# A change to a kernel

A Trainium2 kernel in raw Bass. Each change is traced through the code before it is run; then its result is given, and at the end why.

## The inputs

From the reference program:

~~~python
kernel_name = 'mk_decoder_preln_d2_seqx_r4_165c09'
~~~

The reference program's inputs, by name, type and shape:

~~~text
x: float32 [16, 128, 256]
ctx_1024: float32 [16, 128, 256]
itok_Bx1xSx1_0_63: int32 [16, 1, 128, 1]
mask_BxSxS2_bf0: bool [16, 128, 128]
L0_attn_qk: float32 [256, 256]
L0_attn_ov: float32 [256, 256]
L0_xattn_Wq: float32 [256, 256]
L0_xattn_bq: float32 [256]
L0_xattn_Wk: float32 [256, 256]
L0_xattn_bk: float32 [256]
L0_xattn_Wv: float32 [256, 256]
L0_xattn_bv: float32 [256]
L0_ffn_w_router: float32 [256, 16]
L0_ffn_b_router: float32 [16]
L0_ffn_w1: float32 [1024, 256]
L0_ffn_b1: float32 [1024]
L0_ffn_w2: float32 [256, 1024]
L0_ffn_b2: float32 [256]
L1_attn_w_qkv: float32 [768, 256]
L1_attn_b_qkv: float32 [768]
L1_attn_w_o: float32 [256, 256]
L1_attn_b_o: float32 [256]
L1_xattn_ln_q_w: float32 [256]
L1_xattn_ln_q_b: float32 [256]
L1_xattn_w_q: float32 [256, 256]
L1_xattn_b_q: float32 [256]
L1_xattn_ln_k_w: float32 [256]
L1_xattn_ln_k_b: float32 [256]
L1_xattn_w_k: float32 [256, 256]
L1_xattn_b_k: float32 [256]
L1_xattn_ln_v_w: float32 [256]
L1_xattn_ln_v_b: float32 [256]
L1_xattn_w_v: float32 [256, 256]
L1_xattn_b_v: float32 [256]
L1_xattn_ln_o_w: float32 [256]
L1_xattn_ln_o_b: float32 [256]
L1_xattn_w_o: float32 [256, 256]
L1_xattn_b_o: float32 [256]
L1_ffn_gate_weight: float32 [8, 256]
L1_ffn_w_gate: float32 [8, 128, 256]
L1_ffn_w_up: float32 [8, 128, 256]
L1_ffn_w_down: float32 [8, 256, 128]
L1_ffn_ws_gate: float32 [256, 256]
L1_ffn_ws_up: float32 [256, 256]
L1_ffn_ws_down: float32 [256, 256]
~~~

## The kernel

This version passes the check below. Parts that the changes do not touch are left out, as marked.

~~~python
from contextlib import ExitStack
import numpy as np
import concourse.bass as bass
from concourse import mybir
P = 128
F32 = mybir.dt.float32
BF16 = mybir.dt.bfloat16
F16 = mybir.dt.float16
U8 = mybir.dt.uint8
I32 = mybir.dt.int32
ALU = mybir.AluOpType
ACT = mybir.ActivationFunctionType
AX = mybir.AxisListType
B, S, D = 16, 128, 256
C = D // P
H, DH = 16, 16
PAIRS = B // 2
T = 2 * S
NB, BLOCK, TOPB = 16, 64, 4
FF = NB * BLOCK // P
E, EI, SHI = 8, 128, 256
SH = SHI // P
TOPE = 2
ROUTE_SCALE = 2.5
EPS = 1e-5
NEG = -1.0e30
VEC = {}
# ... lines 28 to 30 left out
NVEC = sum(n for _, n in VEC.values())
ROWS = {}
# ... lines 33 to 35 left out
NROW = sum(n for _, n in ROWS.values())
def program(nc, x, ctxT, ctx, tokq, tokk, mask, ident, causal, expand, vec, rows, lnb,
# ... lines 38 to 40 left out
    with stack:
        def sb(name, shape, dt=F32):
            return stack.enter_context(nc.sbuf_tensor(name, shape, dt))
        def sem(name):
            return stack.enter_context(nc.semaphore(name))
        X = sb("X", [P, B, D])
        idn = sb("idn", [P, P])
        idnb = sb("idnb", [P, P], BF16)
# ... lines 49 to 58 left out
        mb1 = sb("mb1", [P, B, S], BF16)
# ... lines 60 to 71 left out
        def V(name, c=0):
            o = VEC[name][0] + c
            return vecs[:, o:o + 1]
        def R(name):
            o, n = ROWS[name]
            return rws[:, o:o + n]
# ... lines 78 to 83 left out
        xnT = [sb(f"xnT{r}", [P, C, T]) for r in two]
        names = ["pj0", "pj1", "sc0", "sc1", "tp0", "tp1", "ov0", "ov1"]
        bank = {n: stack.enter_context(nc.psum_tensor(n, [P, 512], F32)) for n in names}
        filled = {n: sem(f"filled_{n}") for n in names}
        drained = {n: sem(f"drained_{n}") for n in names}
        used = dict.fromkeys(names, 0)
        qT = [sb(f"qT{r}", [P, C, T]) for r in two]
# ... lines 91 to 117 left out
        hdT = sb("hdT", [P, C, T])
# ... lines 119 to 147 left out
        def sems(names):
            return [sem(n) for n in names.split()]
# ... lines 150 to 176 left out
        def least(n):
            return max(n, 0) if isinstance(n, int) else n
        def past(n):
            return n + 1
        count_reg = {}
        def apart(eng, n):
            if isinstance(n, int):
                return max(n, 0)
            if eng not in count_reg:
                count_reg[eng] = stack.enter_context(eng.register("count"))
            eng.reg_mov(count_reg[eng], n)
            eng.wait_ge(s_const, 64)
            return count_reg[eng]
        def steps(eng, body):
            body(0, 0)
            with eng.Fori(1, PAIRS - 2, 2) as t:
                body(t, 1)
                body(t + 1, 0)
            body(PAIRS - 1, 1)
        def on(t, lo, hi):
            return not isinstance(t, int) or lo <= t <= hi
        PJ_BEFORE = [(1, 1), (2, 2), (2, 1), (2, 2), (3, 4), (1, 1)]
        PJ_AFTER = [(0, 0), (0, 0), (0, 0), (1, 1), (1, 1), (0, 0)]
        PJ_AFTER_D = [(0, 0), (0, 0), (0, 0), (1, 0), (1, 0), (0, 0)]
        PJ_FOLD = 2
        def pj_base(f, b, after=PJ_AFTER):
            n = sum(PAIRS * (PJ_BEFORE[g][b] + after[g][b]) for g in range(f))
            return n + PJ_FOLD * (f >= 3)
        def pj_before(f, b, p, i, after=PJ_AFTER):
            n = pj_base(f, b, after) + PJ_BEFORE[f][b] * p + i
            if isinstance(p, int) and p == 0 and f > 0:
                n -= after[f - 1][b]
            if (f, b, i) == (4, 0, 2):
                return n + after[f][b] * (max(p - 1, 0) if isinstance(p, int) else p - 1)
            return n + after[f][b] * (max(p - 2, 0) if isinstance(p, int) else p - 2)
        def pj_after(f, b, p, i, after=PJ_AFTER):
            n = pj_base(f, b, after) + after[f][b] * p + i
            if isinstance(p, int) and p == PAIRS - 1:
                n += PJ_BEFORE[f + 1][b] if after is PJ_AFTER or (f, b) != (4, 1) else 0
            if (f, b) == (4, 0) and (not isinstance(p, int) or p + 3 <= PAIRS):
                n -= 1
            return n + PJ_BEFORE[f][b] * (min(p + 3, PAIRS) if isinstance(p, int) else p + 3)
        def dr_before(f, b, p, i):
            return pj_before(f, b, p, i, PJ_AFTER_D)
        def dr_step(f, b, p):
            done = p - 1 if not isinstance(p, int) else max(p - 1, 0)
            return pj_base(f, b, PJ_AFTER_D) + PJ_BEFORE[f][b] * (p + 1) + PJ_AFTER_D[f][b] * done
        def dr_after(f, b, p, i):
            return pj_after(f, b, p, i, PJ_AFTER_D)
        PER_PAIR = {"sc0": [1, 4, 2, 4, 4, 5], "sc1": [0, 4, 2, 4, 4, 5],
                    "tp0": [1, 4, 2, 4, 4, 5], "tp1": [1, 4, 2, 4, 4, 5],
                    "ov0": [0, 1, 0, 1, 1, 0], "ov1": [0, 1, 0, 1, 1, 0]}
        def use(f, name, p, i=0):
            return PAIRS * sum(PER_PAIR[name][:f]) + PER_PAIR[name][f] * p + i
        ATT = {1: 0, 3: 1, 4: 2}
        def group(f, p, n):
            return PAIRS * 8 * ATT[f] + 8 * p + n
        def head(g, i):
            return 8 * (i // 2) + 2 * g + i % 2
        def pair(f, p):
            return PAIRS * f + p
        def att(f, p):
            return PAIRS * ATT[f] + p
        def landed(p, r):
            return 8 * p + 16 - 8 * r
        def xadds(f, n):
            return PAIRS * (f - 2) + n
        block = stack.enter_context(nc.Block())
        def xp(p):
            return X[:, bass.ds(2 * p, 2), :]
        def xs(p, j):
            return X[:, bass.ds(2 * p + j, 1), :].rearrange("p o d -> p (o d)")
        def heads(ap):
            return ap.rearrange("p (h d) -> p h d", h=H)
        def over(ap, n):
            return ap.unsqueeze(1).to_broadcast([P, n, ap.shape[1]])
        def along(ap, n):
            return ap.unsqueeze(2).to_broadcast([P, ap.shape[1], n])
        def four(name):
            return bank[name][:, :].rearrange("p (a s) -> p a s", a=4)
        @block.sync
        def _(sp):
# ... lines 259 to 279 left out
            with sp.Fori(2, PAIRS - 1, 2) as p:
                for r in two:
                    sp.wait_ge(filled["pj1"], pj_before(1, 1, p + r - 2, 0) + 1)
                    sp.dma_start(cT[r][:], ctxT[:, :, bass.ds((p + r) * T, T)]).then_inc(s_ct[r], 16)
            for r in two:
# ... lines 285 to 295 left out
        def _(pe):
            mm = nc.tensor.matmul
            def turn(f, p, r):
                pe.wait_ge(xn_done, pair(f, p) + 1)
                pe.wait_ge(drained["pj0"], least(dr_before(f, 0, p, 0)))
                turn_pair("pj0", xn[r])
            def turn_pair(name, src):
                for c in range(C):
                    for j in two:
                        o = c * T + j * S
                        last = nc.tensor.transpose(bank[name][:, o:o + S], src[:, j, c * P:(c + 1) * P], idn[:])
                last.then_inc(filled[name], 1)
            def across(name, w, act, col=0):
                for o in range(C):
                    for c in range(C):
                        last = mm(bank[name][:, o * T:(o + 1) * T], w[:, c, col + o * P:col + (o + 1) * P],
                                  act[:, c, :], start=c == 0, stop=c == C - 1)
                last.then_inc(filled[name], 1)
            def along_tokens(name, act, w, n=D, col=0):
                for j in two:
                    for c in range(C):
                        last = mm(bank[name][:, j * n:(j + 1) * n], act[:, c, j * S:(j + 1) * S],
                                  w[:, c, col:col + n], start=c == 0, stop=c == C - 1)
                last.then_inc(filled[name], 1)
            def body0(t, r):
# ... lines 321 to 327 left out
                if on(t, 0, PAIRS - 1):
                    pe.wait_ge(drained["pj1"], dr_before(0, 1, t, 0) + 1)
                    pe.wait_ge(drained["sc0"], least(use(0, "sc0", t)))
                    for j in two:
                        s = slice(j * S, (j + 1) * S)
# ... lines 333 to 336 left out
                if on(t, 1, PAIRS):
                    p = t - 1
                    pe.wait_ge(drained["tp0"], use(0, "tp0", p) + 1)
                    for c in range(C):
                        for j in two:
# ... lines 342 to 347 left out
                if on(t, 1, PAIRS):
                    pe.wait_ge(drained["tp1"], use(0, "tp1", p) + 1)
                    pe.wait_ge(x_ready[0], past(p))
                    along_tokens("ov0", cnT[q], Wov)
                if on(t, -1, PAIRS - 2):
                    p = t + 1
                    pe.wait_ge(drained["pj0"], dr_before(0, 0, p, 0) + 1)
                    pe.wait_ge(drained["pj1"], least(dr_before(0, 1, p, 0)))
                    across("pj1", Wqk, xnT[q])
            def scores(f, p, r, n, masks):
                name, j, g = f"sc{n % 2}", n // 4, n % 4
                pe.wait_ge(drained[name], least(use(f, name, p, n // 2)))
                if masks is not None:
                    mm(bank[name][:, :], idnb[:],
                       masks[:, bass.ds(2 * p + j, 1), :].to_broadcast([P, 4, S]), start=True, stop=False,
                       skip_group_check=True)
                rows32 = slice(32 * g, 32 * g + 32)
                for c in range(C):
                    last = mm(bank[name][:, c * T:(c + 1) * T], qT[r][rows32, c, j * S:(j + 1) * S],
                              kM[r][rows32, c, j, :, :], start=masks is None, stop=True,
                              skip_group_check=True)
                last.then_inc(filled[name], 1)
            def turn_probs(f, p, n):
                name = f"tp{n % 2}"
                pe.wait_ge(drained[f"sc{n % 2}"], use(f, f"sc{n % 2}", p, n // 2) + 1)
                pe.wait_ge(drained[name], least(use(f, name, p, n // 2)))
                for i in range(4):
                    last = nc.tensor.transpose(bank[name][:, i * S:(i + 1) * S], pr[n % 2][:, i, :], idn[:])
                last.then_inc(filled[name], 1)
            def probs_times_values(f, p, r, n):
                j, g = n // 4, n % 4
                pe.wait_ge(drained[f"tp{n % 2}"], use(f, f"tp{n % 2}", p, n // 2) + 1)
                if g == 0 and isinstance(p, int) and p == 0 and j == 0 and f != 4:
                    pe.wait_ge(x_ready[f - 1], past(PAIRS))
                if n == 0:
# ... lines 383 to 392 left out
                last.then_inc(pv_done, 1)
            def attention(f, masks, before, after, qkv, first={}, first_after={}):
                def body(t, r):
                    q = 1 - r
                    for n in range(8):
                        if n in first and on(t, -1, PAIRS - 2):
                            first[n](t + 1, q)
                        if n in first_after and on(t, 1, PAIRS):
                            first_after[n](t - 1, q)
                        if on(t, 0, PAIRS - 1):
                            if n == 0:
                                qkv(t)
                            scores(f, t, r, n, masks)
                        if n >= 2 and on(t, 0, PAIRS - 1):
                            turn_probs(f, t, n - 2)
                        if n < 2 and on(t, 1, PAIRS):
                            turn_probs(f, t - 1, n + 6)
                        if n >= 4 and on(t, 0, PAIRS - 1):
                            probs_times_values(f, t, r, n - 4)
                        if n < 4 and on(t, 1, PAIRS):
                            probs_times_values(f, t - 1, q, n + 4)
                        if n in before and on(t, -1, PAIRS - 2):
                            before[n](t + 1, q)
                        if n in after and on(t, 1, PAIRS):
                            after[n](t - 1, q)
                return body
            def project_q1(p, r):
                pe.wait_ge(drained["pj1"], least(dr_before(1, 1, p, 1)))
                across("pj1", Wq0, xnT[r])
            def project_k1(p, r):
                pe.wait_ge(s_ct[r], landed(p, r))
                pe.wait_ge(drained["pj0"], dr_before(1, 0, p, 0) + 1)
                across("pj0", Wk0, cT[r])
            def project_v1(p, r):
                pe.wait_ge(drained["pj1"], least(dr_before(1, 1, p, 0)))
                along_tokens("pj1", cT[r], Wv0)
            def ready1(p):
                for b in two:
                    pe.wait_ge(drained[f"pj{b}"], least(dr_step(1, b, p)))
            body1 = attention(1, mb0, {2: lambda p, r: turn(1, p, r), 3: project_k1, 4: project_v1, 6: project_q1},
                      {}, ready1)
            def second(p, r, j):
                if j == 0:
                    pe.wait_ge(drained["tp1"], use(2, "tp1", p, 1) + 1)
                    pe.wait_ge(x_ready[2], past(p))
                for d in range(FF):
                    last = mm(bank["ov0"][:, j * D:(j + 1) * D], hT[r][:, d, j * S:(j + 1) * S],
                              W2[:, d, :], start=d == 0, stop=d == FF - 1)
                if j == 1:
                    last.then_inc(filled["ov0"], 1)
            def body2(t, r):
# ... lines 444 to 450 left out
                        last = nc.tensor.transpose(bank["pj0"][:, j * S:(j + 1) * S], nm[:, j, :], idn[:])
# ... lines 452 to 456 left out
                for c in range(FF):
# ... lines 458 to 464 left out
                    if on(t, 0, PAIRS - 1):
                        name = ("sc0", "sc1", "tp0", "tp1")[c % 4]
                        pe.wait_ge(drained[name], use(2, name, t, c // 4))
                        mm(bank[name][:, 0:T], expb[:, c * P:(c + 1) * P], nmT[r][:, :], start=True, stop=False)
                        for d in range(C):
# ... lines 470 to 472 left out
            def project_q3(p, r):
                pe.wait_ge(drained["pj1"], least(dr_before(3, 1, p, 1)))
                across("pj1", Wqkv, xnT[r], 0)
            def project_k3(p, r):
                pe.wait_ge(drained["pj0"], least(dr_before(3, 0, p, 1)))
                across("pj0", Wqkv, xnT[r], D)
            def project_v3(p, r):
                pe.wait_ge(drained["pj0"], dr_before(3, 0, p, 0) + 1)
                pe.wait_ge(drained["pj1"], least(dr_before(3, 1, p, 0)))
                pe.wait_ge(x_ready[3], least(past(p - 2)))
                along_tokens("pj1", xnT[r], Wqkv, D, 2 * D)
            def turn_heads3(p, r):
                for j in two:
                    pe.wait_ge(drained[f"ov{j}"], use(3, f"ov{j}", p) + 1)
                pe.wait_ge(drained["pj0"], least(dr_after(3, 0, p, 0)))
                turn_pair("pj0", hd[r])
            def project_out3(p, r):
                pe.wait_ge(drained["pj0"], dr_after(3, 0, p, 0) + 1)
                pe.wait_ge(drained["pj1"], least(dr_after(3, 1, p, 0)))
                pe.wait_ge(x_ready[3], past(p))
                along_tokens("pj1", hdT, Wo1)
            def ready3(p):
                for b in two:
                    pe.wait_ge(drained[f"pj{b}"], least(dr_step(3, b, p)))
            body3 = attention(3, None, {2: lambda p, r: turn(3, p, r), 3: project_k3, 4: project_v3, 6: project_q3},
                      {7: project_out3}, ready3, {}, {7: turn_heads3})
            def turn_context(p, r):
                pe.wait_ge(cn_done, p + 1)
                pe.wait_ge(drained["pj1"], least(dr_before(4, 1, p, 0)))
                pe.wait_ge(x_ready[4], least(past(p - 2)))
                turn_pair("pj1", cn[r])
            def project_k4(p, r):
                pe.wait_ge(drained["pj1"], dr_before(4, 1, p, 0) + 1)
                along_tokens("pj1", cnT[r], Wx[:, 1])
            def project_q4(p, r):
                pe.wait_ge(drained["pj0"], dr_before(4, 0, p, 0) + 1)
                along_tokens("pj0", xnT[r], Wx[:, 0])
            def project_v4(p, r):
                turn(4, p, r)
                pe.wait_ge(drained["pj1"], least(dr_before(4, 1, p, 2)))
                along_tokens("pj1", cnT[r], Wx[:, 2])
            def turn_k(p, r):
                pe.wait_ge(ro_done, p + 1)
                pe.wait_ge(drained["pj1"], least(dr_before(4, 1, p, 3)))
                turn_pair("pj1", ro[:, 1])
            def turn_q(p, r):
                pe.wait_ge(roq_done, p + 1)
                pe.wait_ge(drained["pj0"], least(dr_before(4, 0, p, 2)))
                turn_pair("pj0", ro[:, 0])
            def turn_heads4(p, r):
                pe.wait_ge(hn_done, p + 1)
                pe.wait_ge(drained["pj0"], least(dr_after(4, 0, p, 0)))
                turn_pair("pj0", hn)
            def project_out4(p, r):
                pe.wait_ge(drained["pj0"], dr_after(4, 0, p, 0) + 1)
                pe.wait_ge(drained["pj1"], least(dr_after(4, 1, p, 0)))
                pe.wait_ge(x_ready[4], past(p))
                along_tokens("pj1", hdT, Wx[:, 3])
            def ready4(p):
                for b in two:
                    pe.wait_ge(drained[f"pj{b}"], least(dr_step(4, b, p)))
            body4 = attention(4, mb1, {2: project_k4, 3: project_v4, 4: project_q4, 5: turn_k},
                      {6: turn_heads4, 7: project_out4}, ready4, {2: turn_context, 7: turn_q})
            def up(t, r, e):
                name = f"sc{e % 2}"
                if isinstance(t, int) and t == 0 and e < 2:
                    pe.wait_ge(drained[name], least(use(5, name, 0)))
                else:
                    pe.wait_ge(hm_done, least(10 * t + e - 1))
                for i, w in enumerate((Wgate, Wup) if e < E else (Wsg, Wsu)):
                    o = e * P if e < E else (e - E) * P
                    for c in range(C):
                        last = mm(bank[name][:, i * T:(i + 1) * T], w[:, c, o:o + P], xnT[r][:, c, :],
                                  start=c == 0, stop=c == C - 1)
                last.then_inc(filled[name], 1)
            def down(t, e):
                name = f"tp{e % 2}"
                pe.wait_ge(hm_done, 10 * t + e + 1)
                pe.wait_ge(drained[name], least(use(5, name, t, e // 2)))
                w = Wdown[:, e, :] if e < E else Wsd[:, e - E, :]
                for j in two:
                    last = mm(bank[name][:, j * D:(j + 1) * D], hm[e % 2][:, j * S:(j + 1) * S], w,
                              start=True, stop=True)
                last.then_inc(filled[name], 1)
            def body5(t, r):
                q = 1 - r
                if on(t, 0, PAIRS - 1):
                    pe.wait_ge(drained["pj0"], dr_before(5, 0, t, 0) + 1)
                for e in range(E + SH):
                    if on(t, 0, PAIRS - 1):
                        up(t, r, e)
                        if e >= 2:
                            down(t, e - 2)
                    if on(t, 1, PAIRS) and e < 2:
                        down(t - 1, E + SH - 2 + e)
                    if e == 4 and on(t, -1, PAIRS - 2):
                        turn(5, t + 1, q)
                    if e == 6 and on(t, -1, PAIRS - 2):
                        pe.wait_ge(drained["pj0"], dr_before(5, 0, t + 1, 0) + 1)
                        if isinstance(t, int) and t == -1:
                            pe.wait_ge(drained["pj1"], least(dr_before(5, 1, 0, 0)))
                            pe.wait_ge(x_ready[4], past(PAIRS - 1))
                        else:
                            pe.wait_ge(sig_done, t + 1)
                        along_tokens("pj1", xnT[q], Wg, E)
# ... lines 578 to 617 left out
        def _(dve):
            v = nc.vector
            def stats(src, b, m, s_b, s_m, n):
                for j in two:
                    last = v.bn_stats(b[:, j, :], src(j))
                last.then_inc(s_b, 1)
                dve.wait_ge(s_b, apart(dve, n + 1))
                for j in two:
                    last = v.bn_aggr(m[:, j, :], b[:, j, :])
                last.then_inc(s_m, 1)
            def x_stats(f, p, r):
                if f == 0:
                    dve.wait_ge(s_x0 if isinstance(p, int) and p == 0 else s_x1, 16)
                else:
                    dve.wait_ge(x_ready[f - 1], past(p + 1))
                stats(lambda j: xs(p, j), bst[r], mv[r], st_done, mv_done, pair(f, p))
            def normalise(dst, src, m, s, done):
                for j in two:
                    last = v.tensor_scalar(dst[:, j, :], src(j), m[:, j, 0:1], s[:, j:j + 1],
                                           ALU.subtract, ALU.mult)
                last.then_inc(done, 1)
            def x_norm(f, p, r):
                if f == 4:
                    dve.wait_ge(rq_done, p + 1)
                else:
                    dve.wait_ge(rstd_done, pair(f, p) + 1)
                if f == 3:
                    dve.wait_ge(xadd, least(xadds(3, p - 1)))
                normalise(xn[r], lambda j: xs(p, j), mv[r], rq[r] if f == 4 else rstd[r], xn_done)
# ... lines 647 to 674 left out
            def maxima(f, p, n):
                name = f"sc{n % 2}"
                dve.wait_ge(filled[name], use(f, name, p, n // 2) + 1)
                v.tensor_reduce(mx[n % 2][:, :], four(name), AX.X, ALU.max, negate=True).then_inc(mx_done, 1)
            def low_probs(f, p, n):
                name = f"tp{n % 2}"
                dve.wait_ge(pH_done, group(f, p, n) + 1)
                v.tensor_tensor(pL[n % 2][:], four(name), pH[n % 2][:], ALU.subtract).then_inc(drained[name], 1)
            def inverse_sums(f, p, j):
                for i in two:
                    dve.wait_ge(drained[f"sc{i}"], use(f, f"sc{i}", p, 2 * j + 1) + 1)
                v.reciprocal(rin[j][:], psum[j][:])
            def norm_heads(f, p, r, j):
                dve.wait_ge(pv_done, group(f, p, 4 * j + 4))
                v.tensor_reduce(hb[j][:], bank[f"ov{j}"][:, :].rearrange("p (h a d) -> p h d a", h=H, a=2),
                                AX.X, ALU.add).then_inc(hb_done, 1)
                dve.wait_ge(hb_done, 2 * att(f, p) + j + 1)
                v.tensor_tensor(heads(hd[r][:, j, :]), hb[j][:], along(rin[j][:], DH),
                                ALU.mult).then_inc(drained[f"ov{j}"], 1)
            def masked_keys(name, r, bias, o, done):
                src = bank[name][:, o * T:(o + 1) * T].rearrange("p (j s) -> p j s", j=2)
                for i, m in enumerate(("even", "odd")):
                    if bias:
                        last = v.tensor_scalar(kM[r][:, o, :, i, :], src, V(bias, o), V(m), ALU.add, ALU.mult)
                    else:
                        last = v.tensor_scalar(kM[r][:, o, :, i, :], src, V(m), None, ALU.mult)
                if o == C - 1:
                    last.then_inc(done, 1)
            def values(f, p, name, bias):
                dve.wait_ge(vc_done, least(att(f, p)))
                v.tensor_tensor(vf[:], bank[name][:, :].rearrange("p (j d) -> p j d", j=2), over(bias, 2),
                                ALU.add).then_inc(drained[name], 1)
            def add_to_x(name, p, done, n):
                dve.wait_ge(xadd, n)
                v.tensor_tensor(xp(p), bank[name][:, :].rearrange("p (j d) -> p j d", j=2), xp(p),
                                ALU.add).then_inc(done, 1)
            def attention(f, before, after):
                def body(t, r):
                    q = 1 - r
                    for n in range(8):
                        if n == 0 and on(t, -1, PAIRS - 2):
                            x_stats(f, t + 1, q)
                        if on(t, 0, PAIRS - 1):
                            maxima(f, t, n)
                        if n >= 3 and on(t, 0, PAIRS - 1):
                            low_probs(f, t, n - 3)
                        if n < 3 and on(t, 1, PAIRS):
                            low_probs(f, t - 1, n + 5)
                        if n == 0 and on(t, 1, PAIRS):
                            inverse_sums(f, t - 1, 1)
                            norm_heads(f, t - 1, q, 0)
                        if n == 4 and on(t, 1, PAIRS):
                            norm_heads(f, t - 1, q, 1)
                        if n == 4 and on(t, 0, PAIRS - 1):
                            inverse_sums(f, t, 0)
                        if n == (2 if f == 4 else 1) and on(t, -1, PAIRS - 2):
                            x_norm(f, t + 1, q)
                        if n in after and on(t, 1, PAIRS):
                            after[n](t - 1, q)
                        if n in before and on(t, -1, PAIRS - 2):
                            before[n](t + 1, q)
                return body
            def keys1(p, r, o):
                dve.wait_ge(filled["pj0"], pj_before(1, 0, p, 1) + 1)
                masked_keys("pj0", r, "bk0", o, drained["pj0"])
            def vals1(p, r):
                dve.wait_ge(filled["pj1"], pj_before(1, 1, p, 0) + 1)
                values(1, p, "pj1", R("bv0"))
            body1 = attention(1, {4: lambda p, r: keys1(p, r, 0), 5: lambda p, r: (vals1(p, r), keys1(p, r, 1))}, {})
            def body2(t, r):
# ... lines 745 to 752 left out
                if on(t, -1, PAIRS - 2):
                    dve.wait_ge(filled["pj1"], pj_before(2, 1, p, 0) + 1)
                    v.tensor_tensor(lg[:], bank["pj1"][:, 0:2 * NB].rearrange("p (j e) -> p j e", j=2),
                                    over(R("br"), 2), ALU.add).then_inc(drained["pj1"], 1)
                    dve.wait_ge(drained["pj1"], dr_before(2, 1, p, 0) + 1)
                    v.tensor_reduce(lmx[:], lg[:], AX.X, ALU.max).then_inc(lmx_done, 1)
                    dve.wait_ge(lmx_done, p + 1)
                    v.tensor_tensor(lsh[:], lg[:], along(lmx[:], NB), ALU.subtract).then_inc(lsh_done, 1)
# ... lines 761 to 770 left out
                    dve.wait_ge(kept_done, p + 1)
                    v.tensor_scalar(nm[:, :, 0:NB], kept[:, :, 0:NB], -1.5, None, ALU.is_gt).then_inc(nm_done, 1)
            def keys3(p, r, o):
                dve.wait_ge(filled["pj0"], pj_before(3, 0, p, 1) + 1)
                masked_keys("pj0", r, "bk1", o, drained["pj0"])
            def vals3(p, r):
                dve.wait_ge(filled["pj1"], pj_before(3, 1, p, 0) + 1)
                values(3, p, "pj1", R("bv1"))
            def residual3(p, r):
                dve.wait_ge(filled["pj1"], pj_after(3, 1, p, 0) + 1)
                add_to_x("pj1", p, x_ready[3], xadds(3, p + 1))
            body3 = attention(3, {4: lambda p, r: keys3(p, r, 0), 5: lambda p, r: (vals3(p, r), keys3(p, r, 1))}, {7: residual3})
            def cs(r):
                return lambda j: cx[r][:, j, :]
            def ctx_stats(p, r):
                dve.wait_ge(s_cx[r], landed(p, r))
                stats(cs(r), cbst[r], cmv[r], cst_done, cmv_done, p)
            def ctx_norm(p, r):
                dve.wait_ge(crs_done, p + 1)
                normalise(cn[r], cs(r), cmv[r], crs[r], cn_done)
            def biased(p, i):
                dve.wait_ge(filled[f"pj{i}"], pj_before(4, i, p, 1) + 1)
                v.tensor_tensor(rt[:, i], bank[f"pj{i}"][:, :].rearrange("p (j d) -> p j d", j=2),
                                over(bias4[:, i, :], 2), ALU.add).then_inc(drained[f"pj{i}"], 1)
            def swapped(p, i):
                dve.wait_ge(drained[f"pj{i}"], dr_before(4, i, p, 1) + 1)
                src = rt[:, i].rearrange("p j (h d) -> p (j h) d", d=DH)
                dst = rs[:, i].rearrange("p j (h d) -> p (j h) d", d=DH)
                sine = over(R(("sinq", "sink")[i]), 2 * H)
                v.tensor_tensor(dst[:, :, 0:DH:2], src[:, :, 1:DH:2], sine[:, :, 0:DH:2], ALU.mult)
                return v.tensor_tensor(dst[:, :, 1:DH:2], src[:, :, 0:DH:2], sine[:, :, 1:DH:2], ALU.mult)
            def rotate_k(p, r):
                dve.wait_ge(rc_done, least(p))
                biased(p, 1)
                dve.wait_ge(ro_done, least(p))
                swapped(p, 1).then_inc(rs_done, 1)
            def rotate_q(p, r):
                biased(p, 0)
                swapped(p, 0)
                v.tensor_tensor(rc[:, 0].rearrange("p j (h d) -> p (j h) d", d=DH),
                                rt[:, 0].rearrange("p j (h d) -> p (j h) d", d=DH),
                                over(R("cosq"), 2 * H), ALU.mult).then_inc(rcq_done, 1)
            def rotated_q(p, r):
                dve.wait_ge(rcq_done, p + 1)
                v.tensor_tensor(ro[:, 0], rc[:, 0], rs[:, 0], ALU.add).then_inc(roq_done, 1)
            def vals4(p, r):
                dve.wait_ge(filled["pj1"], pj_before(4, 1, p, 2) + 1)
                values(4, p, "pj1", bias4[:, 2, :])
            def keys4(p, r, o):
                dve.wait_ge(filled["pj1"], pj_before(4, 1, p, 3) + 1)
                masked_keys("pj1", r, None, o, drained["pj1"])
            def head_stats(p, r):
                for j in two:
                    dve.wait_ge(drained[f"ov{j}"], use(4, f"ov{j}", p) + 1)
                stats(lambda j: hd[r][:, j, :], hst, hmv, hst_done, hmv_done, p)
            def head_norm(p, r):
                dve.wait_ge(hrs_done, p + 1)
                normalise(hn, lambda j: hd[r][:, j, :], hmv, hrs, hn_done)
            def residual4(p, r):
                dve.wait_ge(filled["pj1"], pj_after(4, 1, p, 0) + 1)
                add_to_x("pj1", p, x_ready[4], xadds(4, p + 1))
            body4 = attention(4, {0: ctx_stats, 1: ctx_norm, 3: rotate_k,
                          4: lambda p, r: (vals4(p, r), rotate_q(p, r)),
                          5: lambda p, r: (rotated_q(p, r), keys4(p, r, 0)), 6: lambda p, r: keys4(p, r, 1)},
                      {4: head_stats, 5: head_norm, 7: residual4})
            def body5(t, r):
                q = 1 - r
                for e in range(E + SH):
                    if on(t, 0, PAIRS - 1):
                        dve.wait_ge(sg_done, 10 * t + e + 1)
                        dve.wait_ge(filled[f"tp{e % 2}"], least(use(5, f"tp{e % 2}", t, e // 2)))
                        v.tensor_tensor(hm[e % 2][:], sg[e % 2][:], bank[f"sc{e % 2}"][:, T:2 * T],
                                        ALU.mult).then_inc(hm_done, 1)
                    if e >= 2 and on(t, 0, PAIRS - 1):
                        accumulate(t, r, e - 2)
                    if e < 2 and on(t, 1, PAIRS):
                        accumulate(t - 1, q, E + SH - 2 + e)
                    p = t + 1
                    if e == 0 and on(t, -1, PAIRS - 2):
                        x_stats(5, p, q)
                    if e == 1 and on(t, -1, PAIRS - 2):
                        x_norm(5, p, q)
                    if e == 7 and on(t, -1, PAIRS - 2):
                        weights(p, q)
            def accumulate(p, r, e):
                name = f"tp{e % 2}"
                dve.wait_ge(filled[name], use(5, name, p, e // 2) + 1)
                if e:
                    other = f"tp{(e - 1) % 2}"
                    dve.wait_ge(drained[other], least(use(5, other, p, (e - 1) // 2) + 1))
                if e < E:
                    for j in two:
# ... lines 863 to 868 left out
            def weights(p, r):
# ... lines 870 to 880 left out
                dve.wait_ge(den_done, p + 1)
                v.tensor_scalar(deni[:], den[:], 1e-20, None, ALU.add).then_inc(sel_done, 1)
                dve.wait_ge(kept5_done, p + 1)
                v.scalar_tensor_tensor(sel[:], kept5[:, :, 0:E], -1.5, ls[:, :, 0:E], ALU.is_lt,
# ... lines 885 to 895 left out
            for i in two:
                o = VEC[f"bq{i}"][0]
                v.tensor_scalar(bq[i][:], vecs[:, o:o + C], (0.25, 0.0625)[i], None, ALU.mult)
            v.tensor_copy(idnb[:], idn[:]).then_inc(s_bf, 1)
            body0(-1, 1)
            steps(dve, body0)
            body1(-1, 1)
            body0(PAIRS, 0)
            dve.wait_ge(s_mask, 48)
            v.tensor_scalar(mb0[:], mask8, NEG, None, ALU.mult).then_inc(s_mb, 1)
            v.tensor_tensor(mb1[:], tk, along(tq[:], S), ALU.not_equal).then_inc(s_eq, 1)
            dve.wait_ge(s_eq, 1)
            v.scalar_tensor_tensor(mb1[:], mb1[:], NEG, over(caus[:], B), ALU.mult, ALU.add).then_inc(s_mb, 1)
            steps(dve, body1)
            dve.wait_ge(s_w[2], 64)
# ... lines 911 to 929 left out
        def _(act):
            a = nc.scalar.activation
            def copy_out(name, dst, n, scale=1.0):
                act.wait_ge(filled[name], n + 1)
                src = bank[name][:, 0:int(np.prod(dst.shape[1:]))]
                if len(dst.shape) == 3:
                    src = src.rearrange("p (a b) -> p a b", b=dst.shape[-1])
                a(dst, src, ACT.Copy, scale=scale).then_inc(drained[name], 1)
# ... lines 938 to 944 left out
                    for j in two:
                        last = a(pr[r][:, j, :], sh[r][:, j, :], ACT.Exp, bias=nmx[r][:, j:j + 1], scale=1.0 / 16.0,
                                 accum_out=rsum[r][:, j:j + 1])
                    last.then_inc(sm0_done, 1)
                if on(t, 1, PAIRS):
                    copy_out("tp1", cnT[q][:], use(0, "tp1", p))
                if on(t, -1, PAIRS - 2):
                    copy_out("pj0", xnT[q][:], pj_before(0, 0, t + 1, 0))
                    copy_out("pj1", qT[q][:], pj_before(0, 1, t + 1, 0))
            def attention(f, vbank, vcount, vslots, before, first={}, first_after={}, after={}):
                def exps(p, n):
                    i, name = n % 2, f"sc{n % 2}"
                    act.wait_ge(mx_done, group(f, p, n) + 1)
                    act.wait_ge(filled[f"tp{i}"], least(use(f, f"tp{i}", p, n // 2)))
                    for k in range(4):
                        h = head(n % 4, k)
                        last = a(pr[i][:, k, :], bank[name][:, k * S:(k + 1) * S], ACT.Exp, bias=mx[i][:, k:k + 1],
                                 accum_out=psum[n // 4][:, h:h + 1])
                    last.then_inc(drained[name], 1)
                def high_probs(p, n):
                    name = f"tp{n % 2}"
                    act.wait_ge(pv_done, least(group(f, p, n) - 1))
                    act.wait_ge(filled[name], use(f, name, p, n // 2) + 1)
                    a(pH[n % 2][:], four(name), ACT.Copy).then_inc(pH_done, 1)
                def value_part(i, p, r, src):
                    ready, done = ((drained[vbank], va_done), (vrest_done, vb_done))[i]
                    act.wait_ge(ready, vcount(p) if i == 0 else att(f, p) + 1)
                    a(v16[r][:, :, :, i, :].rearrange("p j h d -> p (j h) d"),
                      src[:].rearrange("p j (h d) -> p (j h) d", d=DH), ACT.Copy).then_inc(done, 1)
                def body(t, r):
                    q = 1 - r
                    for n in range(8):
                        if n in first and on(t, -1, PAIRS - 2):
                            first[n](t + 1, q)
                        if n in first_after and on(t, 1, PAIRS):
                            first_after[n](t - 1, q)
                        if n >= 3 and on(t, 0, PAIRS - 1):
                            high_probs(t, n - 3)
                        if n < 3 and on(t, 1, PAIRS):
                            high_probs(t - 1, n + 5)
                        if on(t, 0, PAIRS - 1):
                            exps(t, n)
                        if n in before and on(t, -1, PAIRS - 2):
                            before[n](t + 1, q)
                        if n in after and on(t, 1, PAIRS):
                            after[n](t - 1, q)
                        if n == vslots[0] and on(t, -1, PAIRS - 2):
                            value_part(0, t + 1, q, vf)
                        if n == vslots[1] and on(t, -1, PAIRS - 2):
                            value_part(1, t + 1, q, vrest)
                return body
            def queries(f, i):
                def part(p, r):
                    act.wait_ge(filled["pj1"], pj_before(f, 1, p, 1) + 1)
                    for o in range(C):
                        last = a(qT[r][:, o, :], bank["pj1"][:, o * T:(o + 1) * T], ACT.Identity,
                                 bias=bq[i][:, o:o + 1], scale=(0.25, 0.0625)[i])
                    last.then_inc(drained["pj1"], 1)
                return part
# ... lines 1004 to 1006 left out
            def body2(t, r):
# ... lines 1008 to 1011 left out
                for c in range(FF):
                    if c == 1 and on(t, -1, PAIRS - 2):
                        copy_out("pj0", xnT[q][:], pj_before(2, 0, p, 0))
                    if on(t, 0, PAIRS - 1):
                        name = ("sc0", "sc1", "tp0", "tp1")[c % 4]
                        act.wait_ge(filled[name], use(2, name, t, c // 4) + 1)
                        a(hT[r][:, c, :], bank[name][:, 0:T], ACT.Relu, bias=V("b1", c)).then_inc(drained[name], 1)
                    if c == 6 and on(t, -1, PAIRS - 2):
                        act.wait_ge(lsh_done, p + 1)
                        a(le[:, :, 0:NB], lsh[:], ACT.Exp).then_inc(le_done, 1)
            body3 = attention(3, "pj1", lambda p: dr_before(3, 1, p, 0) + 1, (5, 7),
                      {2: lambda p, r: copy_out("pj0", xnT[r][:], pj_before(3, 0, p, 0))}, {7: queries(3, 1)},
                      {7: lambda p, r: copy_out("pj0", hdT[:], pj_after(3, 0, p, 0))})
            body4 = attention(4, "pj1", lambda p: dr_before(4, 1, p, 2) + 1, (5, 6),
                      {3: lambda p, r: copy_out("pj0", xnT[r][:], pj_before(4, 0, p, 0))},
                      {2: lambda p, r: copy_out("pj1", cnT[r][:], pj_before(4, 1, p, 0)),
                       7: lambda p, r: copy_out("pj0", qT[r][:], pj_before(4, 0, p, 2), 0.25)},
                      {}, {6: lambda p, r: copy_out("pj0", hdT[:], pj_after(4, 0, p, 0))})
            def body5(t, r):
                q = 1 - r
                p = t + 1
                for e in range(E + SH):
                    if on(t, 0, PAIRS - 1):
                        act.wait_ge(filled[f"sc{e % 2}"], use(5, f"sc{e % 2}", t, e // 2) + 1)
                        act.wait_ge(hm_done, least(10 * t + e - 1))
                        a(sg[e % 2][:], bank[f"sc{e % 2}"][:, 0:T], ACT.Silu).then_inc(sg_done, 1)
                    if e == 4 and on(t, -1, PAIRS - 2):
                        copy_out("pj0", xnT[q][:], pj_before(5, 0, p, 0))
                    if e == 6 and on(t, -1, PAIRS - 2):
                        act.wait_ge(filled["pj1"], pj_before(5, 1, p, 0) + 1)
                        act.wait_ge(comb_done, p)
                        a(ls[:, :, 0:E], bank["pj1"][:, 0:2 * E].rearrange("p (j e) -> p j e", j=2),
                          ACT.Sigmoid).then_inc(sig_done, 1)
# ... lines 1045 to 1064 left out
        def _(pool):
# ... lines 1066 to 1074 left out
            def inverse(m, e, dst, s_in, s_mid, s_out_, n):
                pool.wait_ge(s_in, apart(pool, n + 1))
                g.tensor_scalar(e[:], m[:, :, 1:2].rearrange("p j o -> p (j o)"), EPS, None, ALU.add).then_inc(s_mid, 1)
                pool.wait_ge(s_mid, apart(pool, n + 1))
                g.tensor_tensor(dst[:], e[:], mhalf[:, 0:2], ALU.pow).then_inc(s_out_, 1)
            def x_inverse(f, p, r):
                inverse(mv[r], ve[r], rstd[r], mv_done, ve_done, rstd_done, pair(f, p))
            def body0(t, r):
                if on(t, -1, PAIRS - 2):
                    x_inverse(0, t + 1, 1 - r)
            def parts(r, i):
                return v16[r][:, :, :, i, :].rearrange("p j h d -> p (j h) d")
            def by_head(ap):
                return ap.rearrange("p j (h d) -> p (j h) d", d=DH)
            def value_rest(f, p, r):
                pool.wait_ge(va_done, apart(pool, att(f, p) + 1))
                g.tensor_tensor(by_head(vrest[:]), by_head(vf[:]), parts(r, 0), ALU.subtract).then_inc(vrest_done, 1)
            def value_last(f, p, r):
                pool.wait_ge(vb_done, apart(pool, att(f, p) + 1))
                g.tensor_tensor(parts(r, 2), by_head(vrest[:]), parts(r, 1), ALU.subtract).then_inc(vc_done, 1)
            def body1(t, r):
                q = 1 - r
                if on(t, -1, PAIRS - 2):
                    x_inverse(1, t + 1, q)
                if on(t, 1, PAIRS):
                    for j in two:
                        pool.wait_ge(drained[f"ov{j}"], apart(pool, use(1, f"ov{j}", t - 1) + 1))
                    g.tensor_tensor(xp(t - 1), xp(t - 1), hd[q][:], ALU.add).then_inc(x_ready[1], 1)
                if on(t, -1, PAIRS - 2):
                    value_rest(1, t + 1, q)
                    value_last(1, t + 1, q)
            def body2(t, r):
                if on(t, -1, PAIRS - 2):
                    x_inverse(2, t + 1, 1 - r)
                    pool.wait_ge(xn_done, apart(pool, pair(2, t + 1) + 1))
                    g.tensor_tensor(xp(t + 1), xp(t + 1), over(R("b2"), 2), ALU.add).then_inc(xadd, 1)
            def body3(t, r):
                q = 1 - r
                p = t + 1
                if on(t, -1, PAIRS - 2):
                    x_inverse(3, p, q)
                    pool.wait_ge(xn_done, apart(pool, pair(3, p) + 1))
                    g.tensor_tensor(xp(p), xp(p), xn[q][:], ALU.add).then_inc(xmid, 1)
                    pool.wait_ge(xmid, apart(pool, p + 1))
                    g.tensor_tensor(xp(p), xp(p), over(R("bo1"), 2), ALU.add).then_inc(xadd, 1)
                if on(t, -1, PAIRS - 2):
                    value_rest(3, p, q)
                    value_last(3, p, q)
# ... lines 1123 to 1154 left out
            def body5(t, r):
                if on(t, -1, PAIRS - 2):
                    x_inverse(5, t + 1, 1 - r)
# ... lines 1158 to 1180 left out
def kernel(**inputs):
# ... lines 1182 to 1184 left out
    def tok(a):
        return a.transpose(1, 0, 2)
    def chunks(w):
        return w.reshape(-1, P, w.shape[1]).transpose(1, 0, 2)
    def cols(a):
        return a.reshape(-1, P).T
    def rep(a):
        return np.broadcast_to(a.reshape(1, -1), (P, a.size))
# ... lines 1193 to 1196 left out
    def angles(pos):
        return np.repeat((pos[:, None] * inv[None, :]).astype(one), 2, axis=1).astype(np.float64)
# ... lines 1199 to 1234 left out
    for name, a in arrays.items():
        a = np.ascontiguousarray(a)
        feed[f"in_{name}"] = a
        args[name] = nc.dram_tensor(f"in_{name}", a.shape, mybir.dt.from_np(a.dtype), kind="ExternalInput").ap()
    args["out"] = nc.dram_tensor("out_x", (P, B, D), F32, kind="ExternalOutput").ap()
# ... lines 1240 to 1243 left out
~~~

## The check

Each version is built for the chip and then run in the instruction-level simulator with its race detector on. The run must end, and the outputs must be finite and agree with the reference within bounds. A version can fail by a data race, a semaphore race, a deadlock, NaN or inf, wrong values, a read of memory that it has not written, or a refusal by the build. The simulator fills memory that was never written with NaN and refuses most reads of bytes that still belong to an earlier tile.

## Change 1, to the kernel above

~~~diff
--- before.py
+++ after.py
@@ -206,15 +206,11 @@
             n = pj_base(f, b, after) + PJ_BEFORE[f][b] * p + i
             if isinstance(p, int) and p == 0 and f > 0:
                 n -= after[f - 1][b]
-            if (f, b, i) == (4, 0, 2):
-                return n + after[f][b] * (max(p - 1, 0) if isinstance(p, int) else p - 1)
             return n + after[f][b] * (max(p - 2, 0) if isinstance(p, int) else p - 2)
         def pj_after(f, b, p, i, after=PJ_AFTER):
             n = pj_base(f, b, after) + after[f][b] * p + i
             if isinstance(p, int) and p == PAIRS - 1:
                 n += PJ_BEFORE[f + 1][b] if after is PJ_AFTER or (f, b) != (4, 1) else 0
-            if (f, b) == (4, 0) and (not isinstance(p, int) or p + 3 <= PAIRS):
-                n -= 1
             return n + PJ_BEFORE[f][b] * (min(p + 3, PAIRS) if isinstance(p, int) else p + 3)
         def dr_before(f, b, p, i):
             return pj_before(f, b, p, i, PJ_AFTER_D)
@@ -354,6 +350,7 @@
                     pe.wait_ge(drained["pj0"], dr_before(0, 0, p, 0) + 1)
                     pe.wait_ge(drained["pj1"], least(dr_before(0, 1, p, 0)))
                     across("pj1", Wqk, xnT[q])
+            WARM = {1: 2, 3: 2, 4: 1}
             def scores(f, p, r, n, masks):
                 name, j, g = f"sc{n % 2}", n // 4, n % 4
                 pe.wait_ge(drained[name], least(use(f, name, p, n // 2)))
@@ -369,8 +366,10 @@
                 last.then_inc(filled[name], 1)
             def turn_probs(f, p, n):
                 name = f"tp{n % 2}"
+                pe.wait_ge(drained[name], use(f, name, p, n // 2))
+                for i in range(WARM[f]):
+                    mm(bank[name][:, :], idnb[:], mb1[:, 0:4, :], start=True, stop=True)
                 pe.wait_ge(drained[f"sc{n % 2}"], use(f, f"sc{n % 2}", p, n // 2) + 1)
-                pe.wait_ge(drained[name], least(use(f, name, p, n // 2)))
                 for i in range(4):
                     last = nc.tensor.transpose(bank[name][:, i * S:(i + 1) * S], pr[n % 2][:, i, :], idn[:])
                 last.then_inc(filled[name], 1)
@@ -504,11 +503,11 @@
             def project_k4(p, r):
                 pe.wait_ge(drained["pj1"], dr_before(4, 1, p, 0) + 1)
                 along_tokens("pj1", cnT[r], Wx[:, 1])
+                turn(4, p, r)
             def project_q4(p, r):
                 pe.wait_ge(drained["pj0"], dr_before(4, 0, p, 0) + 1)
                 along_tokens("pj0", xnT[r], Wx[:, 0])
             def project_v4(p, r):
-                turn(4, p, r)
                 pe.wait_ge(drained["pj1"], least(dr_before(4, 1, p, 2)))
                 along_tokens("pj1", cnT[r], Wx[:, 2])
             def turn_k(p, r):
@@ -531,8 +530,8 @@
             def ready4(p):
                 for b in two:
                     pe.wait_ge(drained[f"pj{b}"], least(dr_step(4, b, p)))
-            body4 = attention(4, mb1, {2: project_k4, 3: project_v4, 4: project_q4, 5: turn_k},
-                      {6: turn_heads4, 7: project_out4}, ready4, {2: turn_context, 7: turn_q})
+            body4 = attention(4, mb1, {2: turn_context, 3: project_k4, 4: project_q4, 5: project_v4, 6: turn_k},
+                      {7: project_out4}, ready4, {7: turn_q}, {7: turn_heads4})
             def up(t, r, e):
                 name = f"sc{e % 2}"
                 if isinstance(t, int) and t == 0 and e < 2:
@@ -729,10 +728,10 @@
                             inverse_sums(f, t, 0)
                         if n == (2 if f == 4 else 1) and on(t, -1, PAIRS - 2):
                             x_norm(f, t + 1, q)
+                        if n in before and on(t, -1, PAIRS - 2):
+                            before[n](t + 1, q)
                         if n in after and on(t, 1, PAIRS):
                             after[n](t - 1, q)
-                        if n in before and on(t, -1, PAIRS - 2):
-                            before[n](t + 1, q)
                 return body
             def keys1(p, r, o):
                 dve.wait_ge(filled["pj0"], pj_before(1, 0, p, 1) + 1)
@@ -816,9 +815,10 @@
             def vals4(p, r):
                 dve.wait_ge(filled["pj1"], pj_before(4, 1, p, 2) + 1)
                 values(4, p, "pj1", bias4[:, 2, :])
-            def keys4(p, r, o):
+            def keys4(p, r):
                 dve.wait_ge(filled["pj1"], pj_before(4, 1, p, 3) + 1)
-                masked_keys("pj1", r, None, o, drained["pj1"])
+                for o in range(C):
+                    masked_keys("pj1", r, None, o, drained["pj1"])
             def head_stats(p, r):
                 for j in two:
                     dve.wait_ge(drained[f"ov{j}"], use(4, f"ov{j}", p) + 1)
@@ -829,10 +829,9 @@
             def residual4(p, r):
                 dve.wait_ge(filled["pj1"], pj_after(4, 1, p, 0) + 1)
                 add_to_x("pj1", p, x_ready[4], xadds(4, p + 1))
-            body4 = attention(4, {0: ctx_stats, 1: ctx_norm, 3: rotate_k,
-                          4: lambda p, r: (vals4(p, r), rotate_q(p, r)),
-                          5: lambda p, r: (rotated_q(p, r), keys4(p, r, 0)), 6: lambda p, r: keys4(p, r, 1)},
-                      {4: head_stats, 5: head_norm, 7: residual4})
+            body4 = attention(4, {0: ctx_stats, 1: ctx_norm, 3: rotate_k, 4: rotate_q,
+                          5: lambda p, r: (rotated_q(p, r), vals4(p, r)), 7: keys4},
+                      {5: head_stats, 6: head_norm, 7: residual4})
             def body5(t, r):
                 q = 1 - r
                 for e in range(E + SH):
@@ -951,7 +950,7 @@
                 if on(t, -1, PAIRS - 2):
                     copy_out("pj0", xnT[q][:], pj_before(0, 0, t + 1, 0))
                     copy_out("pj1", qT[q][:], pj_before(0, 1, t + 1, 0))
-            def attention(f, vbank, vcount, vslots, before, first={}, first_after={}, after={}):
+            def attention(f, vbank, vcount, vslots, before, first={}, first_after={}):
                 def exps(p, n):
                     i, name = n % 2, f"sc{n % 2}"
                     act.wait_ge(mx_done, group(f, p, n) + 1)
@@ -986,8 +985,6 @@
                             exps(t, n)
                         if n in before and on(t, -1, PAIRS - 2):
                             before[n](t + 1, q)
-                        if n in after and on(t, 1, PAIRS):
-                            after[n](t - 1, q)
                         if n == vslots[0] and on(t, -1, PAIRS - 2):
                             value_part(0, t + 1, q, vf)
                         if n == vslots[1] and on(t, -1, PAIRS - 2):
@@ -1022,11 +1019,11 @@
             body3 = attention(3, "pj1", lambda p: dr_before(3, 1, p, 0) + 1, (5, 7),
                       {2: lambda p, r: copy_out("pj0", xnT[r][:], pj_before(3, 0, p, 0))}, {7: queries(3, 1)},
                       {7: lambda p, r: copy_out("pj0", hdT[:], pj_after(3, 0, p, 0))})
-            body4 = attention(4, "pj1", lambda p: dr_before(4, 1, p, 2) + 1, (5, 6),
-                      {3: lambda p, r: copy_out("pj0", xnT[r][:], pj_before(4, 0, p, 0))},
+            body4 = attention(4, "pj1", lambda p: dr_before(4, 1, p, 2) + 1, (6, 7),
                       {2: lambda p, r: copy_out("pj1", cnT[r][:], pj_before(4, 1, p, 0)),
-                       7: lambda p, r: copy_out("pj0", qT[r][:], pj_before(4, 0, p, 2), 0.25)},
-                      {}, {6: lambda p, r: copy_out("pj0", hdT[:], pj_after(4, 0, p, 0))})
+                       3: lambda p, r: copy_out("pj0", xnT[r][:], pj_before(4, 0, p, 0))},
+                      {7: lambda p, r: copy_out("pj0", qT[r][:], pj_before(4, 0, p, 2), 0.25)},
+                      {7: lambda p, r: copy_out("pj0", hdT[:], pj_after(4, 0, p, 0))})
             def body5(t, r):
                 q = 1 - r
                 p = t + 1
~~~

### Trace

1. The hunks, in order.
- `pj_before`/`pj_after`: two phase-4 pj0 corrections removed.
- `WARM`: 2, 2 and 1 dummy matmuls for phases 1, 3 and 4.
- `turn_probs`: the tp wait moves first, then dummies read `idnb` and `mb1[:, 0:4, :]` and write a tp bank.
- PE phase 4: `turn(4)` moves into `project_k4`. The slots become context 2, k 3, q 4, v 5, turn_k 6, turn_q then turn_heads at the start of 7, project_out 7.
- DVE attention: `before` now runs ahead of `after`.
- `keys4` does both chunks. DVE slots become rotate_q 4, rotated_q and vals4 5, keys4 7, head_stats 5, head_norm 6.
- ACT: the `after` argument goes. qT and hdT copies open slot 7, and value parts sit at 6 and 7.

2. Do the pj0 counts match the new order? In step t PE fills pj0 with turn(t+1), q(t+1), turn_q(t+1), turn_heads(t-1). For pair p, turn_q is issued in step p-1. Heads of earlier steps cover pairs 0..p-3, which is p-2 of them, and `first` runs before `first_after`. The generic `max(p - 2, 0)` therefore fits i=2.
- p=0 gives offset 2 with `after[3]` subtracted, since body3(PAIRS) comes later. p=1 gives 3+2=5. p=4 gives 12+2+2=16: twelve earlier fills, two of this pair, heads of pairs 0 and 1.
- turn_heads(p) in step p+1 follows the before-fills of pairs 0..p+2. p=0 gives 9, p=3 gives 3+18=21. p=6 gives 6+24=30, capped at 8 pairs. p=7 gives 7+24+1=32, where the 1 is phase 5's turn issued in body5(-1).
The removed `-1` belonged to heads before turn_q, so these counts agree.

3. And pj1? The fills are context, k, v, turn_k of t+1, then project_out of t-1. Indices 0..3 are unchanged. The drains are the ACT cnT copy, DVE `biased`, `vals4` and `keys4`; `masked_keys` increments only at `o == C - 1`, so there are four per pair. project_out waits for 4*(p+3), including keys4(t+1). DVE must then run keys4 before residual4 in slot 7, and the swapped `before`/`after` order does that. In phase 3 `before` uses 4 and 5 and `after` uses 7, so the swap changes nothing there.

4. Is mb1 written before the dummy matmuls of phase 1? The first are in `turn_probs(1, 0, 0)`, in PE slot 2 of t=0, and no longer behind its sc wait. However `scores(f, t, r, 2)` precedes it on PE and waits `drained["sc0"]` at 8+0+1=9. The ninth drain is `exps(0, 0)`, which waits `mx_done` 1 from `maxima(1, 0, 0)`. DVE runs that in `steps(dve, body1)`, after both writes of mb1; the Trainium skill's VectorE page describes strict issue with a pipeline drain before the next instruction. The chain closes even without the omitted `s_mb` waits. `idnb` is already read by phase 1 `scores`.

5. Can a dummy clobber tp data or leave a residue? It waits `drained[name] >= use(...)`: 8 for phase 1, 56 for phase 3 tp0. That drain is `low_probs`, which itself waits pH_done, so both readers of the bank have finished. At phase 3 entry ACT's phase-2 relu drains supply the count. The dummy output is 512 fp32, exactly one bank, with `start=True, stop=True`. The four transposes then cover columns 0..511. The PSUM page states that matmul writes land in issue order. `filled` is incremented only by the last transpose. The mask values are finite multiples near -1e30, and the bf16 operands have the shape `scores` already uses.

6. Does the slot order deadlock at a middle trip, t=3?
- Slot 2: PE context, ACT cnT copy after exps(2), which needs maxima(2) and turn_probs(0). Both precede it.
- Slot 3: k, then turn(4), needing xn from DVE slot 2. ACT copies xnT; DVE rotate_k needs k.
- Slot 4: q, then DVE rotate_q.
- Slot 5: v needs k drained in DVE slot 3; DVE rotated_q, vals4, then head_stats.
- Slot 6: turn_k needs the Pool rotation; ACT value part 0 needs vals4; DVE head_norm needs Pool hrs.
- Slot 7: PE turn_q needs roq_done; ACT qT copy; turn_heads needs hn_done and that copy; ACT hdT copy; then scores(7), exps(7), keys4, project_out, residual4.
No cycle appears among the printed engines.

7. Could Pool's omitted body4 close one? Head inverse after value_last would now block head_norm in slot 6 against ACT part 1 in slot 7. The old code had the same shape one slot earlier: head_norm 5, part 1 at 6 behind maxima(6). That order would already have hung, so the passing kernel excludes it. value_rest before head inverse works: of DVE's slot 6, part 0 needs only maxima(6), ahead of head_norm. value_rest before the k rotation also works, since v and scores(6) precede turn_k. The exact Pool lines are left out.

8. Are moved buffers safe?
- v16[q] in ACT slot 6: high_probs(t, 3) waits pv_done 8t+2, past all reads by pair t-1.
- kM[q] in DVE slot 7: maxima of step t-1 already followed the last scores that read it.
- qT[q] has the same readers.
- ro[:,0]: rotate_q waited for q(p), issued after turn_q(p-1).
- hn: maxima(t-1, 7) follows the PE turn_heads that read it.
- hdT: turn_heads follows the earlier project_out on PE.
- vf: `values` waits vc_done for the previous pair.
Every reuse has a wait chain.

9. Do the ends hold? At t=-1 only the items of pair 0 run; PE's v precedes turn_k, and vals4 needs vc_done 16 from body3(6). turn_context(0) reuses pj1 after residual3(6), because cn_done comes from a later DVE instruction. At t=PAIRS, body5(-1) has drained its pj0 fill, which count 32 includes. The ACT calls of body3 and body4 match the shortened signature.

10. The riskiest new access is mb1 in phase 1, closed by the `drained["sc0"]` 9 wait of `scores` for n=2. The remaining uncertainty is Pool's unseen order, which the new slots appear to preserve. The forecast is a pass.

Verdict before the run: it passes the check (chance of passing: 87 in 100).

### Result

The version passed the check.

## Why change 1 passed

A near version deadlocked:

~~~text
DeadlockException: Deadlock detected!
simulate(): machine quiescent with 6 timeline(s) still parked — deadlock:
  Core 0: DVE waits for PE, PE waits for ACT, ACT waits for DVE.
  The program has branches, so an instruction said to be still to come may never run.
  Core 0: DVE is stuck at I-5875 (EventSemaphore, just before kernel.py:709): filled_pj1 (Sem101) is 70 and must be >= 71. PE I-2921 (Matmult, kernel.py:306) adds 1 on each pass of its loop, and PE is stuck in that loop at I-3125; 15 more instructions would add to it.
[cut]
~~~

From that version to this one (the hunks that bear on the fault; 9 others are left out):

~~~diff
--- before.py
+++ after.py
@@ -730,8 +729,8 @@
                         if n == (2 if f == 4 else 1) and on(t, -1, PAIRS - 2):
                             x_norm(f, t + 1, q)
+                        if n in before and on(t, -1, PAIRS - 2):
+                            before[n](t + 1, q)
                         if n in after and on(t, 1, PAIRS):
                             after[n](t - 1, q)
-                        if n in before and on(t, -1, PAIRS - 2):
-                            before[n](t + 1, q)
                 return body
             def keys1(p, r, o):
@@ -830,8 +830,7 @@
                 dve.wait_ge(filled["pj1"], pj_after(4, 1, p, 0) + 1)
                 add_to_x("pj1", p, x_ready[4], xadds(4, p + 1))
-            body4 = attention(4, {0: ctx_stats, 1: ctx_norm, 3: rotate_k,
-                          4: rotate_q, 5: lambda p, r: (rotated_q(p, r), vals4(p, r)),
-                          6: lambda p, r: keys4(p, r, 0), 7: lambda p, r: keys4(p, r, 1)},
-                      {4: head_stats, 5: head_norm, 7: residual4})
+            body4 = attention(4, {0: ctx_stats, 1: ctx_norm, 3: rotate_k, 4: rotate_q,
+                          5: lambda p, r: (rotated_q(p, r), vals4(p, r)), 7: keys4},
+                      {5: head_stats, 6: head_norm, 7: residual4})
             def body5(t, r):
                 q = 1 - r
~~~

It could most easily have broken on DVE in phase 4, slot 7, where `keys4` and `residual4` now both sit. The rule comes from the code: a queue runs in order, so the drain that PE needs must precede DVE's wait for PE's next fill.

In step t=1, `residual4` for pair 0 waits for `filled["pj1"]` at `pj_after(4, 1, 0, 0) + 1` = 58+12+1 = 71. The 71st fill is `project_out4`. PE issues it only after `drained["pj1"]` reaches 50+12 = 62, which includes the `o == C - 1` increment of `keys4` for pair 2. Here `if n in before` stands ahead of `if n in after`, so the keys drain the bank first.

The near version also had second-chunk keys in slot 7, but ran `after` first: `residual4`, then `keys4(p, r, 1)`. The message shows this wait: 70 must be >= 71. The cycle between DVE and `project_out4` follows from the code. The printed part of the message names no wait for its edges through ACT; likely they arise because ACT also increments `drained["pj1"]` and itself stalls behind DVE.

The version before change 1 kept its last `keys4` in slot 6, ahead of slot 7's `residual4`, which protected its `after`-first order.

On a chip. No chip run of this version is shown, and a pass in the simulator leaves that open.

The trace in hindsight. The forecast was right. Step 3 decided it: project_out of pair p needs 4*(p+3) phase-4 drains including the keys of pair p+2, which step t = p+1 handles as `keys4(t+1)`, and it credits the swapped `before`/`after` order, which is what the near run lacked.

Step 5 is false in "That drain is `low_probs`" for the phase 1 entry count of 8: phase 0 drains tp1 by `copy_out("tp1", ...)` on ACT; phase 0's tp0 drain is left out.

Step 4 relied on "a pipeline drain before the next instruction" without the VectorE page's warning that the drain is no visibility fence and an unheld op starts earlier.

Step 7 rested on Pool's left-out `body4`, and step 9 partly on left-out phase ordering. The pass settles Pool's order for the simulator only.

To carry over. When work that drains a bank moves into the slot of a wait for that bank's next fill, count which drain the filler needs and check that it is issued first on the same queue.
